# Boot-phase PSUM placement and start gates, and a two-half softmax exponential, in a fused GNN kernel

A Trainium2 kernel in raw Bass, reviewed for correctness before it was run.

## The reference

~~~python
import numpy as np
import jax
import jax.numpy as jnp
def _softmax(x, axis=-1):
    return jax.nn.softmax(x, axis=axis)
def _gelu(x):
    return jax.nn.gelu(x, approximate=True)
def _silu(x):
    return jax.nn.silu(x)
def _sigmoid(x):
    return jax.nn.sigmoid(x)
def _layernorm(x, axis=-1, eps=1e-05):
    m = jnp.mean(x, axis=axis, keepdims=True)
    v = jnp.var(x, axis=axis, keepdims=True)
    return (x - m) / jnp.sqrt(v + eps)
def _scatter_add(tgt, idx, src, axis=0):
    return tgt.at[idx].add(src)
def _segment_sum(src, seg, n):
    return jax.ops.segment_sum(src, seg, n)
kernel_name = 'mk_gnn_preln_d2_gnn_r64_707eb5'
def setup_inputs(seed: int=0):
    np.random.seed(seed)
    _w = jnp.asarray
    def _rec_inputs():
        import jax
        import jax.numpy as jnp
        _gk = jax.random.key(seed)
        x = -0.0005121 + 1.001 * jax.random.normal(jax.random.fold_in(_gk, 1), (100000, 32), jnp.float32)
        src = jax.random.randint(jax.random.fold_in(_gk, 2), (50000,), 0, 100000, jnp.int32)
        dst = jnp.minimum((100000 * jax.random.uniform(jax.random.fold_in(_gk, 3), (50000,)) ** 2.0).astype(jnp.int32), 99999)
        _o = jnp.argsort(dst, stable=True)
        src = src[_o]
        dst = dst[_o]
        edge_attr_2 = jax.random.uniform(jax.random.fold_in(_gk, 11), (50000, 2), jnp.float32, 0.0, 1)
        return (x, src, dst, edge_attr_2)
    x, src, dst, edge_attr_2 = _rec_inputs()
    def _L0_gnn_setup():
        import jax, jax.numpy as jnp
        import numpy as np
        N_NODES = 100000
        N_EDGES = 50000
        IN_CH = 32
        OUT_CH = 32
        DIM = 2
        KSIZE = 3
        def _basis(pseudo):
            p = jnp.clip(pseudo, 0.0, 1.0)
            grid = jnp.linspace(0.0, 1.0, KSIZE, dtype=p.dtype)
            dist = jnp.abs(p[:, :, None] - grid[None, None, :])
            b = jnp.maximum(1.0 - dist * (KSIZE - 1), 0.0)
            basis = jnp.einsum('ea,eb->eab', b[:, 0], b[:, 1])
            return basis.reshape(p.shape[0], -1)
        key = jax.random.key(seed)
        k1, k2, k3, k4, k5, k6 = jax.random.split(key, 6)
        x = jax.random.normal(k1, (N_NODES, IN_CH), dtype=jnp.float32)
        pseudo = jax.random.uniform(k2, (N_EDGES, DIM), dtype=jnp.float32)
        weight = jax.random.normal(k3, (KSIZE * KSIZE, IN_CH, OUT_CH), dtype=jnp.float32) / np.sqrt(IN_CH)
        root_w = jax.random.normal(k4, (OUT_CH, IN_CH), dtype=jnp.float32) / np.sqrt(IN_CH)
        root_b = jax.random.normal(k5, (OUT_CH,), dtype=jnp.float32) * 0.01
        edge_index = jax.random.randint(k6, (2, N_EDGES), 0, N_NODES, dtype=jnp.int64)
        return {'x': x, 'pseudo': pseudo, 'weight': weight, 'root_w': root_w, 'root_b': root_b, 'edge_index': edge_index}
    _L0_gnn_all = _L0_gnn_setup()
    _L0_gnn_in = {k: v for k, v in _L0_gnn_all.items() if k in ('weight', 'root_w', 'root_b')}
    del _L0_gnn_all
    def _L1_gnn_setup():
        import jax, jax.numpy as jnp
        import numpy as np
        H, C = (8, 32)
        N, E = (100000, 25000)
        NEG_SLOPE = 0.2
        LN_EPS = 1e-05
        def layer_norm(x, g, b):
            mu = jnp.mean(x, axis=-1, keepdims=True)
            var = jnp.mean((x - mu) ** 2, axis=-1, keepdims=True)
            return (x - mu) * jax.lax.rsqrt(var + LN_EPS) * g + b
        def gat_conv(x, edge_index, W_gat, att_src, att_dst, bias_gat):
            n = x.shape[0]
            loops = jnp.arange(n, dtype=edge_index.dtype)
            ei = jnp.concatenate([edge_index, jnp.stack([loops, loops])], axis=1)
            src, dst = (ei[0], ei[1])
            xp = (x @ W_gat).reshape(n, H, C)
            a_src = jnp.einsum('nhc,hc->nh', xp, att_src)
            a_dst = jnp.einsum('nhc,hc->nh', xp, att_dst)
            alpha = jax.nn.leaky_relu(a_src[src] + a_dst[dst], NEG_SLOPE)
            m = jax.ops.segment_max(alpha, dst, num_segments=n)
            ea = jnp.exp(alpha - m[dst])
            denom = jax.ops.segment_sum(ea, dst, num_segments=n)
            attn = ea / (denom[dst] + 1e-16)
            msg = xp[src] * attn[..., None]
            out = jax.ops.segment_sum(msg, dst, num_segments=n)
            return out.mean(axis=1) + bias_gat
        key = jax.random.key(seed)
        ks = jax.random.split(key, 8)
        x = jax.random.normal(ks[0], (N, C), dtype=jnp.float32)
        edge_index = jax.random.randint(ks[1], (2, E), 0, N, dtype=jnp.int64)
        s = 1.0 / np.sqrt(C)
        W_gat = jax.random.normal(ks[2], (C, H * C), dtype=jnp.float32) * s
        att_src = jax.random.normal(ks[3], (H, C), dtype=jnp.float32) * s
        att_dst = jax.random.normal(ks[4], (H, C), dtype=jnp.float32) * s
        bias_gat = jnp.zeros((C,), jnp.float32)
        w1 = jax.random.normal(ks[5], (C, 128), dtype=jnp.float32) * s
        b1 = jnp.zeros((128,), jnp.float32)
        w2 = jax.random.normal(ks[6], (128, C), dtype=jnp.float32) / np.sqrt(128)
        b2 = jnp.zeros((C,), jnp.float32)
        g1 = jnp.ones((C,), jnp.float32)
        be1 = jnp.zeros((C,), jnp.float32)
        g2 = jnp.ones((C,), jnp.float32)
        be2 = jnp.zeros((C,), jnp.float32)
        return dict(x=x, edge_index=edge_index, W_gat=W_gat, att_src=att_src, att_dst=att_dst, bias_gat=bias_gat, w1=w1, b1=b1, w2=w2, b2=b2, g1=g1, be1=be1, g2=g2, be2=be2)
    _L1_gnn_all = _L1_gnn_setup()
    _L1_gnn_in = {k: v for k, v in _L1_gnn_all.items() if k in ('W_gat', 'att_src', 'att_dst', 'bias_gat', 'w1', 'b1', 'w2', 'b2', 'g1', 'be1', 'g2', 'be2')}
    del _L1_gnn_all
    return {'x': x, 'src': src, 'dst': dst, 'edge_attr_2': edge_attr_2, 'L0_gnn_weight': _L0_gnn_in['weight'], 'L0_gnn_root_w': _L0_gnn_in['root_w'], 'L0_gnn_root_b': _L0_gnn_in['root_b'], 'L1_gnn_W_gat': _L1_gnn_in['W_gat'], 'L1_gnn_att_src': _L1_gnn_in['att_src'], 'L1_gnn_att_dst': _L1_gnn_in['att_dst'], 'L1_gnn_bias_gat': _L1_gnn_in['bias_gat'], 'L1_gnn_w1': _L1_gnn_in['w1'], 'L1_gnn_b1': _L1_gnn_in['b1'], 'L1_gnn_w2': _L1_gnn_in['w2'], 'L1_gnn_b2': _L1_gnn_in['b2'], 'L1_gnn_g1': _L1_gnn_in['g1'], 'L1_gnn_be1': _L1_gnn_in['be1'], 'L1_gnn_g2': _L1_gnn_in['g2'], 'L1_gnn_be2': _L1_gnn_in['be2']}
def reference(x, src, dst, edge_attr_2, L0_gnn_weight, L0_gnn_root_w, L0_gnn_root_b, L1_gnn_W_gat, L1_gnn_att_src, L1_gnn_att_dst, L1_gnn_bias_gat, L1_gnn_w1, L1_gnn_b1, L1_gnn_w2, L1_gnn_b2, L1_gnn_g1, L1_gnn_be1, L1_gnn_g2, L1_gnn_be2):
    import jax
    import jax.numpy as jnp
    def _L0_gnn_ref(x, pseudo, weight, root_w, root_b, edge_index):
        import jax, jax.numpy as jnp
        import numpy as np
        N_NODES = 100000
        N_EDGES = 50000
        IN_CH = 32
        OUT_CH = 32
        DIM = 2
        KSIZE = 3
        def _basis(pseudo):
            p = jnp.clip(pseudo, 0.0, 1.0)
            grid = jnp.linspace(0.0, 1.0, KSIZE, dtype=p.dtype)
            dist = jnp.abs(p[:, :, None] - grid[None, None, :])
            b = jnp.maximum(1.0 - dist * (KSIZE - 1), 0.0)
            basis = jnp.einsum('ea,eb->eab', b[:, 0], b[:, 1])
            return basis.reshape(p.shape[0], -1)
        row, col = (edge_index[0], edge_index[1])
        basis = _basis(pseudo)
        messages = jnp.einsum('ek,ei,kio->eo', basis, x[row], weight)
        out = jnp.zeros((x.shape[0], weight.shape[2]), dtype=x.dtype).at[col].add(messages)
        degree = jnp.zeros((x.shape[0],), dtype=x.dtype).at[col].add(jnp.ones_like(col, dtype=x.dtype))
        out = out / jnp.maximum(degree, 1.0)[:, None]
        out = out + x @ root_w.T + root_b
        return out
    def _L1_gnn_ref(x, edge_index, W_gat, att_src, att_dst, bias_gat, w1, b1, w2, b2, g1, be1, g2, be2):
        import jax, jax.numpy as jnp
        import numpy as np
        H, C = (8, 32)
        N, E = (100000, 25000)
        NEG_SLOPE = 0.2
        LN_EPS = 1e-05
        def layer_norm(x, g, b):
            mu = jnp.mean(x, axis=-1, keepdims=True)
            var = jnp.mean((x - mu) ** 2, axis=-1, keepdims=True)
            return (x - mu) * jax.lax.rsqrt(var + LN_EPS) * g + b
        def gat_conv(x, edge_index, W_gat, att_src, att_dst, bias_gat):
            n = x.shape[0]
            loops = jnp.arange(n, dtype=edge_index.dtype)
            ei = jnp.concatenate([edge_index, jnp.stack([loops, loops])], axis=1)
            src, dst = (ei[0], ei[1])
            xp = (x @ W_gat).reshape(n, H, C)
            a_src = jnp.einsum('nhc,hc->nh', xp, att_src)
            a_dst = jnp.einsum('nhc,hc->nh', xp, att_dst)
            alpha = jax.nn.leaky_relu(a_src[src] + a_dst[dst], NEG_SLOPE)
            m = jax.ops.segment_max(alpha, dst, num_segments=n)
            ea = jnp.exp(alpha - m[dst])
            denom = jax.ops.segment_sum(ea, dst, num_segments=n)
            attn = ea / (denom[dst] + 1e-16)
            msg = xp[src] * attn[..., None]
            out = jax.ops.segment_sum(msg, dst, num_segments=n)
            return out.mean(axis=1) + bias_gat
        h = gat_conv(x, edge_index, W_gat, att_src, att_dst, bias_gat)
        h = layer_norm(h + x, g1, be1)
        ff = jax.nn.relu(h @ w1 + b1) @ w2 + b2
        return layer_norm(ff + h, g2, be2)
    edge_index = jnp.stack([src, dst])
    h = jnp.maximum(_layernorm(x, axis=-1), 0.0)
    x = x + _L0_gnn_ref(h, edge_attr_2, L0_gnn_weight, L0_gnn_root_w, L0_gnn_root_b, edge_index)
    h = jnp.maximum(_layernorm(x, axis=-1), 0.0)
    x = x + _L1_gnn_ref(h, edge_index, L1_gnn_W_gat, L1_gnn_att_src, L1_gnn_att_dst, L1_gnn_bias_gat, L1_gnn_w1, L1_gnn_b1, L1_gnn_w2, L1_gnn_b2, L1_gnn_g1, L1_gnn_be1, L1_gnn_g2, L1_gnn_be2)
    return x
_drawn_inputs = setup_inputs
def setup_inputs(seed=0):
    import zlib
    import numpy as np
    out = dict(_drawn_inputs(seed))
    spreads = {'L1_gnn_bias_gat': (0.0, 0.1),
     'L1_gnn_b1': (0.0, 0.375),
     'L1_gnn_b2': (0.0, 0.1),
     'L1_gnn_g1': (1.0, 0.2),
     'L1_gnn_be1': (0.0, 0.1),
     'L1_gnn_g2': (1.0, 0.2),
     'L1_gnn_be2': (0.0, 0.1)}
    factors = {'L0_gnn_root_b': 6.909, 'L1_gnn_att_src': 3.348, 'L1_gnn_att_dst': 8.0}
    for name, (base, spread) in spreads.items():
        noise = np.random.default_rng([zlib.crc32(name.encode()), seed]).standard_normal(out[name].shape)
        drawn = base * np.exp(spread * noise) if base else spread * noise
        out[name] = jnp.asarray(drawn.astype(out[name].dtype))
    for name, factor in factors.items():
        out[name] = (out[name] * factor).astype(out[name].dtype)
    return out
~~~

## The kernel before

This version passed the check below.

Parts that the change does not touch are left out, as marked.

~~~python
import concourse.bass as bass
from concourse import mybir
from concourse.alu_op_type import AluOpType as ALU
from contextlib import ExitStack
F32 = mybir.dt.float32
I32 = mybir.dt.int32
ACT = mybir.ActivationFunctionType
AX = mybir.AxisListType
N, E, F, H, HID, KS = 100000, 50000, 32, 8, 128, 9
P = 125
TN = N // P
NB, NJ, CE = 5, 5, 16
SE = NJ * CE
TE = NB * SE
NC = NB * NJ
CN = TN // NC
W = CE * F
G = CE // 4
GF = 4 * F
WT = G * P
EPS = 1e-5
SLOPE = 0.2
DMAS = 16 * CE
N_BOOT = 6 * 4 + 2 + 2 + 2 + 3
UNITS = {"C": 4, "B": 3, "D": 3}
FIRST = {"C": 0, "B": 20, "D": 35}
OUT_DONE = [NB * 32 + 16 * NB * sum(j < n for n in UNITS.values()) for j in range(NJ)]
CREDIT = 4
# ... lines 29 to 45 left out
DIFF_T = (0, 3, 0, 3, 0)
NORMED = (2, 0)
HE = (0, 3, 4, 0, 3)
# ... lines 49 to 59 left out
PER = {name: dict(t=3 * n + (name != "C") * NJ * (3 if name == "B" else 2), c=3 * n + (name != "C") * NJ * 2, f=4 * n,
                  n=3 * n + (name != "C") * NJ, steps=4 * n + {"C": 2 * NJ, "B": 3 * NJ, "D": 3 * NJ + 1}[name])
       for name, n in UNITS.items()}
LOADED = [NB * 16 * (1 + sum(j < n for n in UNITS.values())) for j in range(NJ)]
def gnn_program(nc, x, src, dst, edge_attr, w0, root_w, root_b, w_gat, att_src, att_dst, bias_gat,
                w1, b1, w2, b2, g1, be1, g2, be2, out):
    x1_table = nc.dram_tensor("x1_table", [N + E, F], F32, kind="Internal").ap()
    x1_plain = nc.dram_tensor("x1_plain", [P, TN * F], F32, kind="Internal").ap()
    x1_dst = nc.dram_tensor("x1_dst", [NC, P, W], F32, kind="Internal").ap()
    base_dst = nc.dram_tensor("base_dst", [NC, P, W], F32, kind="Internal").ap()
# ... lines 70 to 74 left out
    with ExitStack() as ctx:
        sb = lambda name, shape, dt=F32: ctx.enter_context(nc.sbuf_tensor(name, shape, dt))
        ps = lambda name: ctx.enter_context(nc.psum_tensor(name, [128, 512], F32))
        sem = lambda name: ctx.enter_context(nc.semaphore(name))
# ... lines 79 to 135 left out
        T = [ps(f"T{i}") for i in range(2)]
        C = [ps(f"C{i}") for i in range(2)]
        V = [ps(f"V{i}") for i in range(4)]
        VE = [V[0], V[1], C[1], T[1]]
# ... lines 140 to 170 left out
        BOOT = 0
        @block.sync
        def _(sp):
            n = [0]
            def load(to, frm, done=None, **kw):
                sp.dma_start(to, frm, **kw).then_inc(done or boot_dma, 16)
                n[0] += done is None
            def index_load(of, b, j, done):
                if done is not None:
                    sp.wait_ge(ring_dma[j], done)
                rows = of.rearrange("(b p j s) -> b p j s", b=NB, p=P, j=NJ)
                sp.dma_start(index[0:P, j, :], rows[b, :, j, :] if isinstance(b, int) else rows[bass.ds(b, 1), :, j, :]).then_inc(index_in[j], 16)
            for j in range(NJ):
                index_load(src, 0, j, None)
            load(dst_i[0:P, :].rearrange("p (b s) -> p b s", b=NB), edge_slots(dst), edges_in)
            load(attr[0:P, :].rearrange("p (b s) -> p b s", b=NB), edge_attr.rearrange("(b p s) a -> p b (s a)", b=NB, p=P), edges_in)
            for j in range(NJ):
                sp.dma_start(nodes[0:P, j, :], x_rows[:, j * 2 * W:(j + 1) * 2 * W]).then_inc(nodes_in[j], 16)
            sp.wait_ge(boot_dve, 1)
            ends = dst.rearrange("(c s) -> s c", s=SE)
            load(row_i[0:1, 0:NB * P], ends[0:1, :], ends_in, allow_slow_non_contiguous=True)
# ... lines 192 to 215 left out
            def a_chunk(b, j, more):
# ... lines 217 to 221 left out
                for to in (x1_rows, x1_plain):
                    sp.dma_start(to[:, bass.ds(c * 2 * W, 2 * W)], nodes[0:P, j, :]).then_inc(nodes_out[j], 16)
                if more:
                    sp.wait_ge(nodes_out[j], (b + 1) * 32)
                    sp.dma_start(nodes[0:P, j, :], x_rows[:, bass.ds((c + NJ) * 2 * W, 2 * W)]).then_inc(nodes_in[j], 16)
            sp.wait_ge(boot_dve, 2)
            with sp.Fori(0, NB - 1) as b:
                for j in range(NJ):
# ... lines 230 to 305 left out
        def _(pool):
            pool.memset(ident[:, :], 0.0).then_inc(boot_pe, 1)
            pool.memset(w0_bd[:, :], 0.0).then_inc(boot_pool, 1)
            pool.memset(root_bd[:, :], 0.0).then_inc(boot_pool, 1)
            pool.memset(w1_q[:, :, :], 0.0).then_inc(boot_pool, 1)
            pool.wait_ge(boot_pe, 1)
            pool.affine_select(out=ident[:, :], in_=ident[:, :], compare_op=ALU.not_equal, fill=1.0, base=0,
                               pattern=[[-1, 128]], channel_multiplier=1).then_inc(boot_pool, 1)
# ... lines 314 to 362 left out
            with pool.Fori(0, NB) as b:
                for j in range(NJ):
                    pool.wait_ge(ring_filled, NC + b * NJ + j + 1)
                    pool.sem_inc(cleared, 1)
                    for s in range(CE):
                        pool.indirect_dma_start(
                            out=out[:, :], out_offset=bass.IndirectOffsetOnAxis(ap=index_out[0:P, j, s:s + 1], axis=0),
                            in_=ring[0:P, j, s * F:(s + 1) * F], in_offset=None,
                            bounds_check=last_row, oob_is_err=False).then_inc(ring_dma[j], 16)
        @block.tensor
        def _(pe):
            tq, cq, vq, fq = Uses(2), Uses(2), Uses(4), Uses(4)
            mm = nc.tensor.matmul
            pe.sem_inc(ring_used, NJ)
            def transpose(rows, then=None):
                at, bank = tq.next()
                pe.wait_ge(t_done, tq.room)
                for g in range(G):
                    i = nc.tensor.transpose(T[bank][:, g * P:(g + 1) * P], rows[:, g * GF:(g + 1) * GF], ident[0:P, 0:P])
                    i.then_inc(t_ready, 1) if g == G - 1 else None
                return at
            def product(cols_T, right, n=GF, bias=None, t_at=None, frees=None):
                at, bank = cq.next()
                pe.wait_ge(c_done, cq.room)
                if t_at is not None:
                    pe.wait_ge(t_done, t_at + 1 + CREDIT)
                if bias is not None:
                    mm(C[bank][0:P, :], ones[:, 0:P], bias_row[:, bias, :], start=True, stop=True, skip_group_check=True)
                for g in range(G):
                    i = mm(C[bank][0:P, g * n:(g + 1) * n], cols_T[:, g * P:(g + 1) * P], right,
                           start=bias is None, stop=True, skip_group_check=True)
                    if g == 0 and frees is not None:
                        i.then_inc(frees, 1)
                i.then_inc(c_ready, 1)
                return at
            pe.wait_ge(boot_pool, 6)
            pe.wait_ge(boot_dve, 2)
            for m in range(2):
                for q, (lo, hi) in enumerate(((0, 4 * P), (4 * P, NB * P))):
                    mm(V[2 * m + q][0:33, 0:hi - lo], ones[0:1, 0:33], row_s[0:1, m * NB * P + lo:m * NB * P + hi],
                       start=True, stop=True).then_inc(boot_pe, 1)
            pe.wait_ge(boot_dma, 16 * N_BOOT)
            nc.tensor.transpose(T[0][:, 0:GF], root_bd[:, :], ident[:, :]).then_inc(boot_pe, 1)
            pe.wait_ge(boot_dve, 4)
            pe.wait_ge(t_done, CREDIT)
            def hidden(nT, quarters=range(4)):
                for t in quarters:
                    at, bank = fq.next()
                    pe.wait_ge(f_done, fq.room)
                    mm(V[4 - fq.depth + bank][:, 0:WT], w1_q[:, t, :], nT, start=True, stop=True).then_inc(f_ready, 1)
            def back(nT):
                at, bank = cq.next()
                pe.wait_ge(c_done, cq.room)
                mm(C[bank][0:P, :], ones[:, 0:P], bias_row[:, 1, :], start=True, stop=True, skip_group_check=True)
                for g in range(G):
                    mm(C[bank][0:P, g * GF:(g + 1) * GF], nT[:, g * P:(g + 1) * P], center[:, :], start=False, stop=True, skip_group_check=True)
                for t in range(4):
                    pe.wait_ge(f_done, fq.at - 3 + t + 1 + CREDIT)
                    for g in range(G):
                        i = mm(C[bank][0:P, (4 * g + t) * F:(4 * g + t + 1) * F], hid[:, t, g * P:(g + 1) * P], w2_c[:, :],
                               start=False, stop=True, skip_group_check=True)
                i.then_inc(c_ready, 1)
            def to_T(cols_T, right, t_at, bias=None, plus=None):
# ... lines 426 to 428 left out
                if plus is not None:
                    mm(T[bank][0:P, :], ident_bias[0:P + 1, 0:P], plus, start=True, stop=True, skip_group_check=True)
                else:
                    mm(T[bank][0:P, :], ones[:, 0:P], bias_row[:, bias, :], start=True, stop=True, skip_group_check=True)
                for g in range(G):
                    i = mm(T[bank][0:P, g * GF:(g + 1) * GF], cols_T[:, g * P:(g + 1) * P], right, start=False, stop=True, skip_group_check=True)
                i.then_inc(t_ready, 1)
            def values(j, g, pieces):
                for q in pieces:
                    at, bank = vq.next()
                    pe.wait_ge(v_done, vq.room)
                    mm(V[bank][0:P, 0:3 * GF], hT[:, HE[j], g * P:(g + 1) * P], w0_bd[:, q * 3 * GF:(q + 1) * 3 * GF],
                       start=True, stop=True).then_inc(v_ready, 1)
            st_t, st = {}, {}
            def a_wave(jx, jh, jv, b):
# ... lines 444 to 448 left out
                def center_rows(k):
                    if jx is not None:
                        if k == 0:
                            pe.wait_ge(ring_dma[jx], (b + 1) * DMAS)
                        if k == 1:
                            pe.wait_ge(nodes_in[jx], (b + 1) * 16)
                        t = transpose(unit(ring, jx) if k == 0 else nodes[0:P, jx, (k - 1) * W:k * W])
                        return t
                def centred(k, t):
                    if jx is not None:
                        st[k] = product(xT[:, k, :], center[:, :], t_at=t, frees=ring_used if k == 0 else None)
                def dense(k):
                    if jh is not None:
                        to_T(hT[:, k, :], root_bd[:, :], h[k], plus=nodes[0:P + 1, jh, (k - 1) * W:k * W])
                def weigh(g, *pieces):
                    if jv is not None:
                        if g == 0 and pieces[0] == 0:
                            pe.wait_ge(t_done, old + 1 + CREDIT)
                        values(jv, g, pieces)
                rows_T(0); rows_T(1)
                weigh(0, 0)
                t = center_rows(0)
                weigh(0, 1, 2)
                centred(0, t); dense(1)
                weigh(1, 0)
                rows_T(2)
                weigh(1, 1, 2)
                t = center_rows(1)
                weigh(2, 0)
                centred(1, t); dense(2)
                weigh(2, 1)
                t = center_rows(2)
                weigh(2, 2); weigh(3, 0)
                centred(2, t)
                weigh(3, 1, 2)
                if jh is not None:
                    st_t["h0"] = h[0]
            def a_block(b, first, last=False):
                for w in range(2 if last else NJ):
                    a_wave(None if last else w, None if first and w == 0 or last and w == 1 else (w - 1) % NJ,
                           None if first and w < 2 else (w - 2) % NJ, b)
            tq.restart(); cq.restart()
            a_block(0, True)
            tq.restart(); cq.restart(); vq.restart()
            lag_t, lags = tq.base - st_t["h0"], {k: cq.base - at for k, at in st.items()}
            with pe.Fori(0, NB - 1) as b:
                tq.loop(b, 8 * NJ); cq.loop(b, 3 * NJ); vq.loop(b, 12 * NJ)
                st_t["h0"] = tq.base - lag_t; st.update({k: cq.base - lag for k, lag in lags.items()})
                a_block(b + 1, False)
                tq.end(NB - 1, 8 * NJ); cq.end(NB - 1, 3 * NJ); vq.end(NB - 1, 12 * NJ)
            st_t["h0"] = tq.base - lag_t; st.update({k: cq.base - lag for k, lag in lags.items()})
            a_block(None, False, True)
            st.clear()
            tq.restart()
            for half in (0, 1):
                pe.wait_ge((tails_ready, carry_ready)[half], 1)
                for bb in range(NB):
                    at, bank = tq.next()
                    pe.wait_ge(t_done, tq.room)
                    if half == 0:
                        nc.tensor.transpose(T[bank][0:F + 1, 0:P], tails[0:P, bb * (F + 1):(bb + 1) * (F + 1)], ident[0:P, 0:P]).then_inc(t_ready, 1)
                    else:
                        nc.tensor.transpose(T[bank][0:P, 0:F + 1], a_carry[:, bb * P:(bb + 1) * P], ident[0:F + 1, 0:F + 1]).then_inc(t_ready, 1)
            def wave_products(wave, loaded, gathered):
                t = {}
# ... lines 514 to 535 left out
                if "n3" in wave:
                    back(xT[:, 2, :])
                if "e2" in wave and wave["e2"][0] == "B":
                    to_T(hT[:, 0, :], base_bd[:, :], bias=0, t_at=t["e2"])
                    product(hT[:, 0, :], att_bd[:, :, :].rearrange("f t h -> f (t h)"), n=8 * H)
# ... lines 541 to 591 left out
            def x_values(j, g):
                if g == 0:
                    pe.wait_ge(t_done, st["x"] + 1 + CREDIT)
                for q in range(2):
                    at, bank = vq.next()
                    pe.wait_ge(v_done, vq.room)
                    mm(VE[bank][0:P, :], hT[:, DIFF_T[j], g * P:(g + 1) * P], gat_bd[:, q * 512:(q + 1) * 512],
                       start=True, stop=True).then_inc(v_ready, 1)
            def e_block(x_block, y_block):
# ... lines 601 to 603 left out
                for j in range(NJ):
                    y2 = y and j > 0
                    if y2:
                        pe.wait_ge(row_ready, y_block * NJ + j)
# ... lines 608 to 614 left out
                    if x: x_values(j, 2)
                    if x and j + 1 < NJ: x_rows(j + 1, x_block * NJ + j + 1)
                    if x: x_values(j, 3)
                    if y2: back(xT[:, 2, :])
# ... lines 619 to 623 left out
                if x:
                    at, bank = tq.next()
                    pe.wait_ge(t_done, tq.room)
                    pe.wait_ge(tails_ready, 1 + 2 + x_block + 1)
                    nc.tensor.transpose(T[bank][:, 0:P], tails[0:P, 0:128], ident[0:P, 0:P]).then_inc(t_ready, 1)
                if y:
                    back(xT[:, 2, :])
                if x:
                    at, bank = tq.next()
                    pe.wait_ge(t_done, tq.room)
                    pe.wait_ge(carry_ready, 1 + 2 + x_block + 1)
                    nc.tensor.transpose(T[bank][0:P, 0:128], carry_row[:, :], ident[:, :]).then_inc(t_ready, 1)
            e_block(0, None)
            tq.restart(); cq.restart(); vq.restart(); fq.restart()
            with pe.Fori(0, NB - 1) as b:
                tq.loop(b, 2 * NJ + 2); cq.loop(b, NJ); vq.loop(b, 8 * NJ); fq.loop(b, 4 * NJ)
                e_block(b + 1, b)
                tq.end(NB - 1, 2 * NJ + 2); cq.end(NB - 1, NJ); vq.end(NB - 1, 8 * NJ); fq.end(NB - 1, 4 * NJ)
            e_block(None, NB - 1)
        @block.scalar
        def _(act):
            tq, cq, fq, nq = Uses(2), Uses(2), Uses(4), Uses()
            act.sem_inc(t_done, CREDIT)
            act.sem_inc(f_done, CREDIT)
            act.wait_ge(boot_dve, 4)
            def evac(to, rows=128, width=WT, func=ACT.Copy, **kw):
                at, bank = tq.next()
                act.wait_ge(t_ready, at + 1)
                nc.scalar.activation(to, T[bank][0:rows, 0:width], func, **kw).then_inc(t_done, 1)
            def square(k, rows=None):
                if rows is None:
                    at, bank = cq.next()
                    act.wait_ge(c_ready, at + 1)
                    rows = C[bank][0:P, :]
                nc.scalar.activation(unit(sq, k), rows, ACT.Square).then_inc(sq_ready, 1)
            def root(k):
                at, _ = nq.next()
                act.wait_ge(var_ready, at + 1)
                nc.scalar.activation(unit(std, k), unit(var, k), ACT.Sqrt, scale=1.0 / F, bias=cols[0:P, 3:4]).then_inc(std_ready, 1)
            def hidden(quarters=range(4)):
                for t in quarters:
                    at, bank = fq.next()
                    act.wait_ge(f_ready, at + 1)
                    nc.scalar.activation(hid[:, t, :], V[4 - fq.depth + bank][:, 0:WT], ACT.Relu, bias=cols[:, 0:1]).then_inc(f_done, 1)
            def affine():
                evac(xT[:, 2, :], func=ACT.Identity, scale=cols[:, 1:2], bias=cols[:, 2:3])
            def a_wave(jx, jh):
# ... lines 671 to 675 left out
                if h:
                    evac(nodes[0:P, jh, W:2 * W], rows=P, width=W)
                    act.wait_ge(t_done, tq.at + 1 + CREDIT)
                    act.sem_inc(nodes_ready, 1)
                if x: root(1); evac(xT[:, 2, :]); square(2)
            def a_block(first, last=False):
                for w in range(2 if last else NJ):
                    a_wave(None if last else w, None if first and w == 0 or last and w == 1 else (w - 1) % NJ)
            a_block(True)
            tq.restart(); cq.restart()
            with act.Fori(0, NB - 1) as b:
                tq.loop(b, 8 * NJ); cq.loop(b, 3 * NJ); nq.loop(b, 3 * NJ)
                a_block(False)
# ... lines 689 to 696 left out
            def wave_block(name, before):
                for wave in waves(name, before):
# ... lines 699 to 710 left out
                    if "e2" in wave:
                        if wave["e2"][0] == "B":
                            evac(nodes[0:P, wave["e2"][1], W:2 * W], rows=P, width=W)
                            act.wait_ge(t_done, tq.at + 1 + CREDIT)
                            act.sem_inc(base_ready, 1)
                        cq.next()
                    if "n3" in wave and "e1" in wave: root(3)
                    elif "n3" in wave: late.append(3)
                    if "e1" in wave: square(0)
            before = None
            for name in "CBD":
                per = PER[name]
                tq.restart(); cq.restart(); fq.restart()
                wave_block(name, before)
                with act.Fori(0, NB - 1) as b:
                    tq.loop(b, per["t"]); cq.loop(b, per["c"]); fq.loop(b, per["f"]); nq.loop(b, per["n"])
                    wave_block(name, name)
                    tq.end(NB - 1, per["t"]); cq.end(NB - 1, per["c"]); fq.end(NB - 1, per["f"]); nq.end(NB - 1, per["n"])
                before = name
            wave_block(None, "D")
            tq.restart()
            for m in range(2):
                if m == 1:
                    act.wait_ge(exp_in, 1)
                    nc.scalar.activation(beta[0:P, :], beta[0:P, :], ACT.Exp).then_inc(exp_ready, 1)
                    nc.scalar.activation(self_logit[0:P, :], self_logit[0:P, :], ACT.Exp, scale=-1.0).then_inc(exp_ready, 1)
                for k in range(0, 2 * NB, 4):
                    n = min(4, 2 * NB - k) * P
                    evac(s_ends[:, 1 + k * P:1 + k * P + n], rows=H, width=n)
                evac(carry[0:P, 0:2 * NB * H], rows=P, width=2 * NB * H)
            tq.restart(); cq.restart(); tq.depth, cq.depth, fq.depth = 1, 1, 2; fq.restart()
            def x_stage(c):
                nc.scalar.activation(stage[0:P, :], diff[0:P, bass.ds(c * W, W)], ACT.Copy).then_inc(stage_ready, 1)
            def e_block(x_block, y_block):
                x, y = x_block is not None, y_block is not None
                if x:
                    x_stage(x_block * NJ)
                    evac(hT[:, DIFF_T[0], :])
                for j in range(NJ):
                    y2, more = y and j > 0, x and j + 1 < NJ
                    if y2: affine()
                    if more: x_stage(x_block * NJ + j + 1)
                    if y:
                        act.wait_ge(sum_ready, y_block * NJ + j + 1)
                        square(2, unit(hrow, 1))
                    if y2: hidden((0, 1))
                    if y2 and j > 1: root(3)
                    if y: root(2)
                    if y2: hidden((2, 3))
# ... lines 760 to 767 left out
            tq.restart(); cq.restart(); fq.restart()
            with act.Fori(0, NB - 1) as b:
                tq.loop(b, 2 * NJ + 2); cq.loop(b, NJ); fq.loop(b, 4 * NJ); nq.loop(b, 2 * NJ)
                e_block(b + 1, b)
# ... lines 772 to 774 left out
        def _(dve):
            v = nc.vector
            steps = Uses()
            R = NB * P
# ... lines 779 to 781 left out
            def step(i):
                at, _ = steps.next()
                i.then_inc(dve_step, 1)
                dve.wait_ge(dve_step, at + 1)
            dve.sem_inc(c_done, CREDIT)
            dve.sem_inc(v_done, CREDIT)
            dve.sem_inc(msgs_done, CREDIT)
            v.memset(cols[:, 3:4], EPS)
            v.memset(bias_row[:, :, :], 0.0)
            v.memset(next_i[:, :], -1).then_inc(boot_dve, 1)
            for a, value in ((ones, 1.0), (gat_bd, 0.0), (center, 0.0), (att_bd, 0.0), (src_bd, 0.0),
                             (stage, 0.0), (cont, 0.0), (cont_next, 0.0), (row_cont, 0.0), (row_pass, 0.0),
                             (row_pass_back, 0.0), (tails_row, 0.0), (carry_last, 0.0), (tails, 0.0), (carry_row, 0.0)):
                i = v.memset(a[:, :] if len(a.shape) == 2 else a[:, :, :], value)
            step(i)
            for t in range(4):
                q = slice(t * F, (t + 1) * F)
                i = v.memset(center[q, q], 1.0 / F)
            step(i)
            dve.wait_ge(boot_pool, 6)
            step(v.tensor_tensor(center[:, :], ident[:, :], center[:, :], ALU.subtract))
            dve.wait_ge(ends_in, 64)
            v.tensor_copy(row_s, row_i[0:1, :]).then_inc(boot_dve, 1)
            dve.wait_ge(edges_in, 32)
            u = attr[0:P, :]
            hat = hats[0:P, :].rearrange("p (k t a) -> p a k t", a=2, k=3)
            of = lambda k: hats[0:P, k * 2 * TE:(k + 1) * 2 * TE]
            step(v.tensor_scalar(u, u, 1.0, 0.0, ALU.min, ALU.max))
            v.tensor_scalar(of(0), u, -2.0, 1.0, ALU.mult, ALU.add)
            v.tensor_scalar(of(1), u, 0.5, None, ALU.subtract)
            step(v.tensor_scalar(of(2), u, 1.0, 2.0, ALU.subtract, ALU.mult))
            v.tensor_scalar(of(0), of(0), 0.0, None, ALU.max)
            v.tensor_scalar(of(2), of(2), 1.0, 0.0, ALU.add, ALU.max)
# ... lines 815 to 823 left out
            d = blocks(dst_f)
            same = (d[:, :, 1:SE], d[:, :, 0:SE - 1])
            v.tensor_tensor(blocks(cont)[:, :, 1:SE], *same, ALU.is_equal)
            v.tensor_tensor(blocks(cont_next)[:, :, 0:SE - 1], *same, ALU.is_equal)
            v.tensor_tensor(blocks(head), d, d[:, :, 0:1].to_broadcast([P, NB, SE]), ALU.is_equal)
            v.tensor_tensor(blocks(tail), d, d[:, :, SE - 1:SE].to_broadcast([P, NB, SE]), ALU.is_equal)
            nxt, on, spare = hrow[0:P, 0, 0:NB], hrow[0:P, 1, 0:TE], hrow[0:P, 2, 0:TE]
            v.tensor_copy(nxt, next_i[0:P, :])
            step(v.tensor_copy(spare, scatter_to[0:P, :]))
            step(v.tensor_copy(on, cont_next[0:P, :]))
            step(v.tensor_tensor(on.rearrange("p (b s) -> p b s", b=NB)[:, :, SE - 1], d[:, :, SE - 1], nxt, ALU.is_equal))
            step(v.tensor_tensor(spare, spare, dst_f[0:P, :], ALU.subtract))
            step(v.tensor_tensor(spare, spare, on, ALU.mult))
            step(v.tensor_tensor(spare, spare, dst_f[0:P, :], ALU.add))
            v.tensor_copy(scatter_to[0:P, :], spare)
            dve.wait_ge(boot_pe, 5)
            for m in range(2):
                v.tensor_copy(row_f[:, m * NB * P:m * NB * P + 4 * P], V[2 * m][0:33, 0:4 * P])
                i = v.tensor_copy(row_f[:, m * NB * P + 4 * P:(m + 1) * NB * P], V[2 * m + 1][0:33, 0:P])
            step(i)
            v.tensor_tensor(row_cont[:, 1:R], row_f[:, 1:R], row_f[:, R:2 * R - 1], ALU.is_equal)
            step(v.tensor_tensor(whole, row_f[:, 0:R], row_f[:, R:2 * R], ALU.is_equal))
            v.tensor_tensor(row_pass[:, 1:R], row_cont[:, 1:R], whole[:, 0:R - 1], ALU.mult)
            v.tensor_tensor(row_pass_back[:, 0:R - 1], row_cont[:, 1:R], whole[:, 1:R], ALU.mult)
            dve.wait_ge(boot_dma, 16 * N_BOOT)
            dve.wait_ge(boot_pe, 6)
            step(v.tensor_copy(root_bd[:, :], T[0][:, 0:GF]))
            v.memset(var[:, :, :], 0.0).then_inc(boot_dve, 2)
            def spread(k):
                at, _ = nq.next()
                dve.wait_ge(sq_ready, at + 1)
                v.tensor_reduce(unit(var, k), slots(unit(sq, k)), AX.X, ALU.add).then_inc(var_ready, 1)
                return at
            def scale_of(k, at):
                dve.wait_ge(std_ready, at + 1)
                step(v.reciprocal(unit(rstd, k), unit(std, k)))
            def bank_ready():
                at, bank = cq.next()
                dve.wait_ge(c_ready, at + 1)
                return at, C[bank][0:P, :]
            def relu_rows(k, at):
                _, rows = bank_ready()
                scale_of(k, at)
                v.scalar_tensor_tensor(out=slots(unit(hrow, k)), in0=slots(rows), scalar=0.0, in1=wide(unit(rstd, k)),
                                       op0=ALU.max, op1=ALU.mult).then_inc(c_done, 1)
# ... lines 869 to 881 left out
            def make_weights():
# ... lines 883 to 887 left out
                for t in range(4):
                    q = slice(t * F, (t + 1) * F)
                    v.tensor_copy(att_bd[q, t, :], att_vec[q, :])
                    v.tensor_copy(src_bd[q, t, :], att_vec[q, 0:H])
                mean = hrow[:, 3, H * F:H * F + H]
                step(v.tensor_reduce(mean, heads(gat[:, :]), AX.X, ALU.add))
                step(v.tensor_scalar(mean, mean, 1.0 / F, None, ALU.mult))
                step(v.tensor_tensor(heads(tmp), heads(gat[:, :]), mean.unsqueeze(2).to_broadcast([128, H, F]), ALU.subtract))
                for t in range(4):
                    q = slice(t * F, (t + 1) * F)
                    i = v.tensor_scalar(gat_bd[q, :].rearrange("p (h t o) -> p h t o", h=H, t=4)[:, :, t, :], heads(hrow[q, 3, 0:H * F]),
                                        1.0 / H, None, ALU.mult)
# ... lines 900 to 904 left out
                step(v.tensor_scalar(m1, m1, 1.0 / F, None, ALU.mult))
                v.tensor_tensor(w2_c[:, :], w2_c[:, :], m1.to_broadcast([128, F]), ALU.subtract)
                for k in range(2):
                    m2 = hrow[0:1, 3, 301 + k:302 + k]
# ... lines 909 to 914 left out
            def a_wave(x, cv):
# ... lines 916 to 945 left out
                if back: sum_of()
            def a_block(b, first, last=False):
                for w in range(2 if last else NJ):
                    a_wave(not last, None if first and w < 2 else b * NJ + w - 2)
# ... lines 950 to 982 left out
            step(v.reciprocal(degree[0:P, :], degree[0:P, :]))
            def finish_rows(x1_part, to, at, signal, with_be2=False):
                at_c = rows_over_std(3, at)
                if not with_be2:
                    v.tensor_tensor(slots(x1_part), slots(x1_part), be2_b[0:P, :].unsqueeze(1).to_broadcast([P, CE, F]), ALU.add)
                dve.wait_ge(c_done, at_c + 1 + CREDIT)
                step(v.tensor_tensor(slots(unit(hrow, 3)), slots(unit(hrow, 3)), g2_b[0:P, :].unsqueeze(1).to_broadcast([P, CE, F]), ALU.mult))
                v.tensor_tensor(to, x1_part, unit(hrow, 3), ALU.add).then_inc(signal, 1)
            heads_of = lambda a: a[0:P, :].rearrange("p (h t) -> p h t", h=H)
            def logits_dst(c):
# ... lines 993 to 997 left out
                own = heads_of(self_logit)[:, :, now]
                v.tensor_tensor(own, logits[:, 0:H, :], heads_of(beta)[:, :, now], ALU.add).then_inc(c_done, 1)
                dve.wait_ge(c_done, cq.at + 1 + CREDIT)
                step(v.scalar_tensor_tensor(out=own, in0=own, scalar=SLOPE, in1=own, op0=ALU.mult, op1=ALU.max))
# ... lines 1002 to 1078 left out
                v.tensor_tensor(s_in[0], s_ends[:, 0:R], row_cont[0:H, :], ALU.mult)
                v.memset(s_in[1][:, R - 1:R], 0.0)
                step(v.tensor_tensor(s_in[1][:, 0:R - 1], s_ends[:, R + 2:2 * R + 1], row_cont[0:H, 1:R], ALU.mult))
                v.tensor_tensor_scan(s_carry[0], row_pass[0:H, :], s_in[0], 0.0, ALU.mult, op)
                v.tensor_tensor_scan(s_carry[1][:, ::-1], row_pass_back[0:H, ::-1], s_in[1][:, ::-1], 0.0, ALU.mult, op).then_inc(carry_ready, 1)
                at, _ = tq.next()
                dve.wait_ge(t_done, at + 1 + CREDIT)
                for d, mask in enumerate((head, tail)):
                    step(v.tensor_tensor(by(masked), mask[0:P, :].rearrange("p (b s) -> p b s", b=NB).unsqueeze(1).to_broadcast([P, H, NB, SE]),
                                         carry[0:P, 0:2 * NB * H].rearrange("p (d b h) -> p d h b", d=2, h=H)[:, d].unsqueeze(3).to_broadcast([P, H, NB, SE]),
                                         ALU.mult))
                    step(v.tensor_tensor(a[0:P, :], a[0:P, :], masked[0:P, :], op))
            for j in range(4):
                dve.wait_ge(nodes_out[j], OUT_DONE[j])
                dve.wait_ge(ring_saved[j], NB * 32)
            v.memset(s_ends[:, 0:1], 0.0)
            to_segments(self_logit)
            join(self_logit, ALU.max)
            step(v.tensor_tensor(beta[0:P, :], beta[0:P, :], self_logit[0:P, :], ALU.subtract))
            dve.sem_inc(exp_in, 1)
            dve.wait_ge(exp_ready, 2)
            for h in range(H):
                i = v.tensor_tensor_scan(heads_of(denom)[:, h, :], cont[0:P, :], heads_of(beta)[:, h, :], 0.0, ALU.mult, ALU.add)
            step(i)
            to_segments(denom)
            join(denom, ALU.add)
            step(v.scalar_tensor_tensor(out=denom[0:P, :], in0=self_logit[0:P, :], scalar=1e-16, in1=denom[0:P, :], op0=ALU.add, op1=ALU.add))
            step(v.reciprocal(denom[0:P, :], denom[0:P, :]))
            step(v.tensor_tensor(beta[0:P, :], beta[0:P, :], denom[0:P, :], ALU.mult))
            for a in (tails_row, carry_last):
                i = v.memset(a[:, :], 0.0)
            step(i)
            dve.sem_inc(softmax_done, 1)
            tq.restart(); cq.restart(); vq.restart(); tq.depth, cq.depth = 1, 1; rq.restart()
            def x_products(c, g, pending):
                rq.next()
                dve.wait_ge(msgs_done, rq.room)
                for q in range(2):
                    at, bank = vq.next()
                    dve.wait_ge(v_ready, at + 1)
                    to = (g % 2) * H * GF + q * 512
                    v.tensor_tensor(weighted[0:P, to:to + 512].rearrange("p (h t o) -> p h t o", h=4, t=4),
                                    VE[bank][0:P, :].rearrange("p (h t o) -> p h t o", h=4, t=4),
                                    heads_of(beta)[:, 4 * q:4 * q + 4, bass.ds(c * CE + 4 * g, 4)].unsqueeze(3).to_broadcast([P, 4, 4, F]),
                                    ALU.mult).then_inc(v_done, 1)
                pending.append((g, at))
            def x_sum(c, pending):
                g, at = pending.pop(0)
                dve.wait_ge(v_done, at + 1 + CREDIT)
                v.tensor_reduce(diff[0:P, bass.ds(c * W + g * GF, GF)],
                                weighted[0:P, (g % 2) * H * GF:(g % 2 + 1) * H * GF].rearrange("p (h c) -> p c h", h=H),
                                AX.X, ALU.add).then_inc(msgs_done, 1)
            def e_block(x_block, y_block):
# ... lines 1132 to 1145 left out
                def y_finish(j):
# ... lines 1147 to 1150 left out
                    dve.wait_ge(ring_filled, NC + c + 1)
                    dve.sem_inc(rows_used, 1)
                for j in range(NJ):
                    cx = x_block * NJ + j if x else None
                    if y: y_sum(j)
                    if x: x_products(cx, 0, pending)
                    if y and j > 1: spreads["ff"] = spread(3)
                    if y: spreads["sum"] = spread(2)
                    if x: x_products(cx, 1, pending); x_sum(cx, pending)
# ... lines 1160 to 1188 left out
            with dve.Fori(0, NB - 1) as b:
                STEPS = 3 + 5 * NJ
# ... lines 1191 to 1195 left out
_INS = ["x", "src", "dst", "edge_attr_2", "L0_gnn_weight", "L0_gnn_root_w", "L0_gnn_root_b", "L1_gnn_W_gat",
        "L1_gnn_att_src", "L1_gnn_att_dst", "L1_gnn_bias_gat", "L1_gnn_w1", "L1_gnn_b1", "L1_gnn_w2", "L1_gnn_b2",
        "L1_gnn_g1", "L1_gnn_be1", "L1_gnn_g2", "L1_gnn_be2"]
def kernel(**inputs):
# ... lines 1200 to 1204 left out
    for name in _INS:
        a = np.ascontiguousarray(inputs[name])
        arrays[f"in_{name}"] = a
        args.append(nc.dram_tensor(f"in_{name}", a.shape, mybir.dt.from_np(a.dtype), kind="ExternalInput").ap())
    out = nc.dram_tensor("out_rows", (N, F), F32, kind="ExternalOutput").ap()
# ... lines 1210 to 1213 left out
~~~

## The change

The change shortens two serial stretches. At the start, the boot matmuls and the root-weight transpose move into V banks only, so PE and ScalarE can run the first centring wave while VectorE is still doing boot work. PE takes the `boot_dve` 4 gate at wave 1, where the transposed `root_bd` is first used. In the softmax, the subtract, exp and scan chain over `beta` is cut into two groups of four heads, so ScalarE and VectorE overlap, and the `self_logit` exponential is awaited only where it is read.

~~~diff
--- before.py
+++ after.py
@@ -398,13 +398,13 @@
             pe.wait_ge(boot_pool, 6)
             pe.wait_ge(boot_dve, 2)
             for m in range(2):
                 for q, (lo, hi) in enumerate(((0, 4 * P), (4 * P, NB * P))):
-                    mm(V[2 * m + q][0:33, 0:hi - lo], ones[0:1, 0:33], row_s[0:1, m * NB * P + lo:m * NB * P + hi],
+                    to = V[1][0:33, m * 128:m * 128 + P] if q else V[2 * m][0:33, 0:4 * P]
+                    mm(to, ones[0:1, 0:33], row_s[0:1, m * NB * P + lo:m * NB * P + hi],
                        start=True, stop=True).then_inc(boot_pe, 1)
             pe.wait_ge(boot_dma, 16 * N_BOOT)
-            nc.tensor.transpose(T[0][:, 0:GF], root_bd[:, :], ident[:, :]).then_inc(boot_pe, 1)
-            pe.wait_ge(boot_dve, 4)
+            nc.tensor.transpose(V[3][:, 256:256 + GF], root_bd[:, :], ident[:, :]).then_inc(boot_pe, 1)
             pe.wait_ge(t_done, CREDIT)
             def hidden(nT, quarters=range(4)):
                 for t in quarters:
                     at, bank = fq.next()
@@ -484,8 +484,10 @@
                 if jh is not None:
                     st_t["h0"] = h[0]
             def a_block(b, first, last=False):
                 for w in range(2 if last else NJ):
+                    if first and w == 1:
+                        pe.wait_ge(boot_dve, 4)
                     a_wave(None if last else w, None if first and w == 0 or last and w == 1 else (w - 1) % NJ,
                            None if first and w < 2 else (w - 2) % NJ, b)
             tq.restart(); cq.restart()
             a_block(0, True)
@@ -644,9 +646,9 @@
         def _(act):
             tq, cq, fq, nq = Uses(2), Uses(2), Uses(4), Uses()
             act.sem_inc(t_done, CREDIT)
             act.sem_inc(f_done, CREDIT)
-            act.wait_ge(boot_dve, 4)
+            act.wait_ge(boot_dve, 2)
             def evac(to, rows=128, width=WT, func=ACT.Copy, **kw):
                 at, bank = tq.next()
                 act.wait_ge(t_ready, at + 1)
                 nc.scalar.activation(to, T[bank][0:rows, 0:width], func, **kw).then_inc(t_done, 1)
@@ -730,10 +732,12 @@
             wave_block(None, "D")
             tq.restart()
             for m in range(2):
                 if m == 1:
-                    act.wait_ge(exp_in, 1)
-                    nc.scalar.activation(beta[0:P, :], beta[0:P, :], ACT.Exp).then_inc(exp_ready, 1)
+                    for k in range(2):
+                        half = beta[0:P, k * H * TE // 2:(k + 1) * H * TE // 2]
+                        act.wait_ge(exp_in, k + 1)
+                        nc.scalar.activation(half, half, ACT.Exp).then_inc(exp_ready, 1)
                     nc.scalar.activation(self_logit[0:P, :], self_logit[0:P, :], ACT.Exp, scale=-1.0).then_inc(exp_ready, 1)
                 for k in range(0, 2 * NB, 4):
                     n = min(4, 2 * NB - k) * P
                     evac(s_ends[:, 1 + k * P:1 + k * P + n], rows=H, width=n)
@@ -838,17 +842,17 @@
             v.tensor_copy(scatter_to[0:P, :], spare)
             dve.wait_ge(boot_pe, 5)
             for m in range(2):
                 v.tensor_copy(row_f[:, m * NB * P:m * NB * P + 4 * P], V[2 * m][0:33, 0:4 * P])
-                i = v.tensor_copy(row_f[:, m * NB * P + 4 * P:(m + 1) * NB * P], V[2 * m + 1][0:33, 0:P])
+                i = v.tensor_copy(row_f[:, m * NB * P + 4 * P:(m + 1) * NB * P], V[1][0:33, m * 128:m * 128 + P])
             step(i)
             v.tensor_tensor(row_cont[:, 1:R], row_f[:, 1:R], row_f[:, R:2 * R - 1], ALU.is_equal)
             step(v.tensor_tensor(whole, row_f[:, 0:R], row_f[:, R:2 * R], ALU.is_equal))
             v.tensor_tensor(row_pass[:, 1:R], row_cont[:, 1:R], whole[:, 0:R - 1], ALU.mult)
             v.tensor_tensor(row_pass_back[:, 0:R - 1], row_cont[:, 1:R], whole[:, 1:R], ALU.mult)
             dve.wait_ge(boot_dma, 16 * N_BOOT)
             dve.wait_ge(boot_pe, 6)
-            step(v.tensor_copy(root_bd[:, :], T[0][:, 0:GF]))
+            step(v.tensor_copy(root_bd[:, :], V[3][:, 256:256 + GF]))
             v.memset(var[:, :, :], 0.0).then_inc(boot_dve, 2)
             def spread(k):
                 at, _ = nq.next()
                 dve.wait_ge(sq_ready, at + 1)
@@ -1093,16 +1097,18 @@
                 dve.wait_ge(ring_saved[j], NB * 32)
             v.memset(s_ends[:, 0:1], 0.0)
             to_segments(self_logit)
             join(self_logit, ALU.max)
-            step(v.tensor_tensor(beta[0:P, :], beta[0:P, :], self_logit[0:P, :], ALU.subtract))
-            dve.sem_inc(exp_in, 1)
-            dve.wait_ge(exp_ready, 2)
+            for k in range(2):
+                half = slice(k * H * TE // 2, (k + 1) * H * TE // 2)
+                v.tensor_tensor(beta[0:P, half], beta[0:P, half], self_logit[0:P, half], ALU.subtract).then_inc(exp_in, 1)
             for h in range(H):
+                dve.wait_ge(exp_ready, 1 + h // (H // 2))
                 i = v.tensor_tensor_scan(heads_of(denom)[:, h, :], cont[0:P, :], heads_of(beta)[:, h, :], 0.0, ALU.mult, ALU.add)
             step(i)
             to_segments(denom)
             join(denom, ALU.add)
+            dve.wait_ge(exp_ready, 3)
             step(v.scalar_tensor_tensor(out=denom[0:P, :], in0=self_logit[0:P, :], scalar=1e-16, in1=denom[0:P, :], op0=ALU.add, op1=ALU.add))
             step(v.reciprocal(denom[0:P, :], denom[0:P, :]))
             step(v.tensor_tensor(beta[0:P, :], beta[0:P, :], denom[0:P, :], ALU.mult))
             for a in (tails_row, carry_last):
~~~

## The check

The check is the build for the chip, then a run in the instruction-level simulator with its race detector on. The run must end, and the outputs must be finite and agree with the reference within bounds. The ways it can end:

A. it passes
B. a data race: two accesses to the same memory (SBUF, PSUM or DRAM) that nothing orders, a PSUM bank conflict among them
C. a semaphore race: a wait that different increments can meet, or an increment or clear that is not ordered with a wait and can change what the wait sees
D. deadlock or hang: instructions wait on each other for ever, whether the build finds the cycle, the simulator stops, or the run times out
E. NaN or inf turns up in an output or on the way
F. wrong values: finite, but they differ from the reference by more than the check allows
G. a read of memory that was never written or still holds another tile's data, or an access out of bounds
H. the build refuses the kernel: no space, an operand or instruction that the hardware rules do not allow, or a check of the builder such as low-precision accumulation
I. the chip stops the program with an error

## The review, before the run

**1. Early start of ScalarE and PE (riskiest).** ScalarE now waits for `boot_dve` 2. PE reaches wave 0 after `boot_pool` 6, `boot_dve` 2, `boot_dma` and `t_done`.

Wave 0 is `a_wave(0, None, None, 0)`, so `dense` and `weigh` do nothing. PE transposes `ring` and `nodes` into T and multiplies `xT` by `center` into C.
- `center` is finished by a `step(...)` before the `row_s` copy that raises `boot_dve` to 2. `ones` and `cols[:, 3:4]` (EPS) are written earlier still.
- `ident` is covered by `boot_pool` 6.
- The transposed `root_bd` is first read by `to_T` in wave 1. That comes after the new `pe.wait_ge(boot_dve, 4)`, which follows the stepped `root_bd` copy.
- `cols[:, 0:3]` come from boot DMAs. PE waits for `16 * N_BOOT`, and ScalarE's later reads follow PE's `t_ready` and `f_ready`.
- `root(0)` waits for `var_ready`, which `spread` raises after the `var` memset in VectorE order.

Before `boot_dve` 4, ScalarE can therefore write only `xT` and `sq`; `std` is held back by `var_ready`. VectorE's visible boot scratch in that interval includes `hrow`, `attr`, `hats`, `dst_f`, `row_f` and `whole`. `row_s` is read only by PE, ahead of wave 0 in PE order. `row_s` and `whole` are used unsliced, so they look like views of other buffers, and their declarations are not shown. A view over `xT` or `sq` would now race. This place deserves the least trust.

**2. PSUM in boot.** The four matmuls write `V[0][0:33, 0:500]`, `V[1][0:33, 0:125]`, `V[2][0:33, 0:500]` and `V[1][0:33, 128:253]`. The VectorE copies read exactly those slices.
- The second start matmul in V[1] clears written-bits but not data (the Trainium skill, "PSUM — Partial Sum Buffer"). Its columns are disjoint and both groups are closed by `stop=True`. `transpose` already puts four groups in one bank.
- The root transpose writes `V[3][:, 256:384]`, inside the 512 columns, and VectorE reads the same slice after `boot_pe` 6.
- While VectorE copies V[0] to V[2] after `boot_pe` 5 (pool 1 plus matmuls 4), PE touches V[3], then T and C. These are different banks, so there is no collision.
- `values` first writes V in wave 2, behind the wave-1 gate and so after all boot reads. T[0] no longer holds boot data when wave 0 overwrites it.

**3. Deadlock at boot.** The third wave-0 product waits for `c_done`, so PE may block until VectorE leaves boot. VectorE's boot needs `boot_pe` 6, which PE raised earlier, plus the pool and the DMAs. It needs nothing from wave 0, so there is no cycle. The gate sits in `a_block(0, True)` only, outside `Fori`, so it runs once.

**4. Split exponential.** `H*TE//2` is 8·400/2 = 1600, which is four heads of 400. The `(h t)` layout therefore splits at heads 0–3 and 4–7.
- VectorE raises `exp_in` to 1 and then 2 on completion of each subtract. ScalarE waits for `k + 1` before each half. The two engines work on disjoint columns.
- `exp_ready` reaches 1 and 2 for the halves and 3 for `self_logit`. Scan h waits for `1 + h // 4`, so heads 0–3 need 1 and heads 4–7 need 2.
- The in-place `self_logit` exp runs after `exp_in` 2, so both subtract reads are done. VectorE reads it again only after `exp_ready` 3.
- `join(denom)` needs later ScalarE evacuations. ScalarE reaches these after its three exps, which wait only on the completed subtracts.
- Each semaphore has one producing engine in program order.
- The subtract's own `step` is gone, but the scans wait on `exp_ready`, which implies the subtract. `step` counts itself through `steps.next()`, so later waits shift consistently.

**5. Numerics and shapes.** Operations and operands are the same per element. Only placement and chunking change, and no new operand form appears.

What stays open is the hidden aliasing of boot scratch. The rest closes.

A 77%, B 12%, C 2%, D 3%, E 1%, F 2%, G 1%, H 2%, I 0%.

Forecast: A

## The result

The version failed with a data race.

~~~text
RaceCondition: Single-core race (core 0)
WRITE(var) without proper synchronization with prior op WRITE(var) which is DVE instruction #64, but this WRITE is only synchronized with DVE instructions through #63.
Prior Instruction I-8792 : DVE Memset out=[dt.float32@var_set:[[64, 128], [1, 64]]] mode=Const constant=0  update:S[boot_dve]+=2
Current Instruction I-8794 : DVE TensorReduce wait:S[sq_ready]>=1 out=[dt.float32@var_set:[[64, 125], [1, 16]]] in=[dt.float32@sq_set:[[2048, 125], [32, 16], [1, 32]]] op=AluOpType.add axis=AxisListType.X  update:S[var_ready]++1
~~~

## The repair

A later version passed the same check. Against the failing version:

~~~diff
--- before.py
+++ after.py
@@ -846,19 +846,19 @@
                 i = v.tensor_copy(row_f[:, m * NB * P + 4 * P:(m + 1) * NB * P], V[1][0:33, m * 128:m * 128 + P])
             step(i)
             v.tensor_tensor(row_cont[:, 1:R], row_f[:, 1:R], row_f[:, R:2 * R - 1], ALU.is_equal)
             step(v.tensor_tensor(whole, row_f[:, 0:R], row_f[:, R:2 * R], ALU.is_equal))
             v.tensor_tensor(row_pass[:, 1:R], row_cont[:, 1:R], whole[:, 0:R - 1], ALU.mult)
             v.tensor_tensor(row_pass_back[:, 0:R - 1], row_cont[:, 1:R], whole[:, 1:R], ALU.mult)
             dve.wait_ge(boot_dma, 16 * N_BOOT)
             dve.wait_ge(boot_pe, 6)
             step(v.tensor_copy(root_bd[:, :], V[3][:, 256:256 + GF]))
-            v.memset(var[:, :, :], 0.0).then_inc(boot_dve, 2)
+            dve.sem_inc(boot_dve, 2)
             def spread(k):
                 at, _ = nq.next()
                 dve.wait_ge(sq_ready, at + 1)
                 v.tensor_reduce(unit(var, k), slots(unit(sq, k)), AX.X, ALU.add).then_inc(var_ready, 1)
                 return at
             def scale_of(k, at):
                 dve.wait_ge(std_ready, at + 1)
                 step(v.reciprocal(unit(rstd, k), unit(std, k)))
             def bank_ready():
~~~

## Why

**The fault.** `v.memset(var[:, :, :], 0.0).then_inc(boot_dve, 2)` writes all of `var`. The first `spread` then writes part of the same bytes with `v.tensor_reduce(unit(var, k), ...)`. Both run on VectorE, and after the change no semaphore wait orders the second after the completion of the first.

The memset is not wrapped in `step(...)`, so VectorE itself never waits for it. Its only completion signal is the `boot_dve` increment. The increments shown are 1 on the `next_i` memset, 1 on the `row_s` copy and 2 on this memset. A wait for 2 therefore does not prove that the memset has finished; it takes a wait above 2, such as the old wait for 4.

**How the old version ordered it.** The order came round through other engines:
- PE waited for `boot_dve` 4 before wave 0, and ScalarE waited for it before any activation.
- ScalarE's first Square, which raises `sq_ready`, therefore came after the memset.
- `spread` waits with `dve.wait_ge(sq_ready, at + 1)`, so VectorE learned of its own memset's completion through that wait.

**What the change broke.** It lowered ScalarE's wait to 2 and moved PE's wait to `w == 1`. In wave 0, PE can transpose and centre and ScalarE can square, all with `boot_dve` at 2. `sq_ready` can now reach 1 while the memset is unfinished or not yet issued.

**The tool's numbers.** The memset is VectorE instruction #64, and the reduce is known to follow only #63. The last VectorE wait before the memset belongs to `step(v.tensor_copy(root_bd[:, :], V[3][:, 256:256 + GF]))`. That copy stands directly ahead of the memset, so it fits #63, though the message does not name it. The reduce waits for `sq_ready` at 1, which makes it the first `spread`. It writes 16 columns on 125 partitions, inside the 64 columns on 128 partitions that the memset zeroes.

**The repair.** The one changed line replaces the memset with `dve.sem_inc(boot_dve, 2)`. The earlier write is gone, and the reported pair with it. The count still reaches 4, so PE's gate at wave 1 still opens. The bare increment does not come too early for that gate, because the preceding `step` has already waited for the `root_bd` copy, which the gate protects.

This is a cure and not a silencing. The repaired run passed, so no read in that run depended on the zeros. That agrees with the code, where `root(k)` reads `unit(var, k)` only after `var_ready`, which `spread` raises on writing it.

Two other fixes would restore an order and keep the memset: `step` on the memset followed by a bare increment of 2, or ScalarE's old wait for 4. The second would give back part of the overlap. Neither was run.

**What has nothing to do with it.** The repaired version keeps two of the boot matmuls in V[1], the transpose in V[3], the moved gates and the split exponential, and it passed. The early start exposed the race, but with the memset gone the check passed with the early start kept.

**Not settled.** The tool stopped at the first pair. Whether the later `spread` calls on other units of `var` would also have been reported is not shown.

## On a chip

Nothing shown settles it. The Trainium skill, "VectorE: DVE Perf Modes", says the pipeline drain between VectorE operations is not a data-visibility fence and reports stale same-engine reads after writes, but it reports no test of two successive writes. If a late zero did land over the sum before ScalarE read it, ScalarE would take the square root of EPS alone and the rows would be scaled wrongly; in-order writes would hide the fault.

## The review in hindsight

The review met the exact pair and closed it wrongly: "`root(0)` waits for `var_ready`, which `spread` raises after the `var` memset in VectorE order." It took program order on VectorE as enough for the two writes and did not ask which wait covers the memset for VectorE itself.

The printed code argues against that. Many dependent VectorE operations are ordered by `step(...)`, which makes VectorE wait for its own result, or by another semaphore wait, and the memset is not wrapped in `step`. Its only signal is `boot_dve`, and the change lowers ScalarE's wait on that signal and moves PE's. Tracing `sq_ready` back through Square, the centring product and the gates shows that nothing on the path now waits for 4.

The sentence also looked only at ScalarE's read of `var` and not at the two VectorE writes. The 12% on B rested on hidden aliasing of boot scratch, which is a different cause, and the repaired run passed with that layout unchanged. The findings on PSUM, the boot deadlock and the exponential agree with that run.

## What to carry to other kernels

When a cross-engine wait is lowered or moved, list every write that the old value covered, including writes of the engine that raises the semaphore. An engine may have been learning of its own earlier completion through a round trip over the others. Program order on VectorE does not replace a wait in this check, even for two writes. If the earlier write is a clear that nothing reads, removing it takes that pair away. Check then that the semaphore count it carried is kept, and that a bare increment in its place still follows the completion of every earlier operation that the waiters rely on.
